# Tensor-engine waits that guard the double-buffered PSUM outputs of the second node transform and of the mix-and-route stage

A Trainium2 kernel in raw Bass, reviewed for correctness before it was run.

## The reference

~~~python
import numpy as np
import jax
import jax.numpy as jnp
def _softmax(x, axis=-1):
    return jax.nn.softmax(x, axis=axis)
def _gelu(x):
    return jax.nn.gelu(x, approximate=True)
def _silu(x):
    return jax.nn.silu(x)
def _sigmoid(x):
    return jax.nn.sigmoid(x)
def _layernorm(x, axis=-1, eps=1e-05):
    m = jnp.mean(x, axis=axis, keepdims=True)
    v = jnp.var(x, axis=axis, keepdims=True)
    return (x - m) / jnp.sqrt(v + eps)
def _scatter_add(tgt, idx, src, axis=0):
    return tgt.at[idx].add(src)
def _segment_sum(src, seg, n):
    return jax.ops.segment_sum(src, seg, n)
kernel_name = 'mk_gnn_ffn_d1_gnn_r8_e6436f'
def setup_inputs(seed: int=0):
    np.random.seed(seed)
    _w = jnp.asarray
    def _rec_inputs():
        import jax
        import jax.numpy as jnp
        _gk = jax.random.key(seed)
        x = -0.000364 + 1 * jax.random.normal(jax.random.fold_in(_gk, 1), (1250, 768), jnp.float32)
        src = jax.random.randint(jax.random.fold_in(_gk, 2), (20000,), 0, 1250, jnp.int32)
        dst = jax.random.randint(jax.random.fold_in(_gk, 3), (20000,), 0, 1250, jnp.int32)
        _o = jnp.argsort(dst, stable=True)
        src = src[_o]
        dst = dst[_o]
        return (x, src, dst)
    x, src, dst = _rec_inputs()
    def _L0_gnn_setup():
        import jax, jax.numpy as jnp
        import numpy as np
        N = 2500
        E_RAND = 40000
        NEG_SLOPE = 0.2
        def gat_layer(x, W, a_src, a_dst, bias, src, dst, heads, out_c, concat):
            n = x.shape[0]
            h = (x @ W).reshape(n, heads, out_c)
            al_s = jnp.einsum('nhc,hc->nh', h, a_src)
            al_d = jnp.einsum('nhc,hc->nh', h, a_dst)
            e = jax.nn.leaky_relu(al_s[src] + al_d[dst], NEG_SLOPE)
            m = jax.ops.segment_max(e, dst, num_segments=n)
            ex = jnp.exp(e - m[dst])
            z = jax.ops.segment_sum(ex, dst, num_segments=n)
            alpha = ex / (z[dst] + 1e-16)
            msg = h[src] * alpha[:, :, None]
            out = jax.ops.segment_sum(msg, dst, num_segments=n)
            out = out.reshape(n, heads * out_c) if concat else out.mean(axis=1)
            return out + bias
        key = jax.random.key(seed)
        ks = jax.random.split(key, 10)
        x = jax.random.normal(ks[0], (N, 768), dtype=jnp.float32)
        src = jax.random.randint(ks[1], (E_RAND,), 0, N)
        dst = jax.random.randint(ks[2], (E_RAND,), 0, N)
        loop = jnp.arange(N)
        edge_index = jnp.stack([jnp.concatenate([src, loop]), jnp.concatenate([dst, loop])])
        s = 1.0 / np.sqrt(768.0)
        W1 = jax.random.normal(ks[3], (768, 768), dtype=jnp.float32) * s
        a_src1 = jax.random.normal(ks[4], (8, 96), dtype=jnp.float32) * 0.1
        a_dst1 = jax.random.normal(ks[5], (8, 96), dtype=jnp.float32) * 0.1
        b1 = jnp.zeros((768,), dtype=jnp.float32)
        W2 = jax.random.normal(ks[6], (768, 768), dtype=jnp.float32) * s
        a_src2 = jax.random.normal(ks[7], (1, 768), dtype=jnp.float32) * 0.1
        a_dst2 = jax.random.normal(ks[8], (1, 768), dtype=jnp.float32) * 0.1
        b2 = jnp.zeros((768,), dtype=jnp.float32)
        return {'x': x, 'edge_index': edge_index, 'W1': W1, 'a_src1': a_src1, 'a_dst1': a_dst1, 'b1': b1, 'W2': W2, 'a_src2': a_src2, 'a_dst2': a_dst2, 'b2': b2}
    _L0_gnn_all = _L0_gnn_setup()
    _L0_gnn_in = {k: v for k, v in _L0_gnn_all.items() if k in ('W1', 'a_src1', 'a_dst1', 'b1', 'W2', 'a_src2', 'a_dst2', 'b2')}
    del _L0_gnn_all
    def _L0_ffn_setup():
        import jax, jax.numpy as jnp
        import numpy as np
        D = 768
        M = 384
        G = 4
        E = 8
        KG = 2
        KE = 4
        EPS = 1e-06
        def _topk_gates(logits, k):
            top, idx = jax.lax.top_k(logits, k)
            gates = jax.nn.softmax(top, axis=-1)
            gates = jnp.where(gates >= EPS, gates, jnp.zeros_like(gates))
            return (gates, idx)
        key = jax.random.key(seed)
        ks = jax.random.split(key, 9)
        x = jax.random.normal(ks[0], (1, 1024, D), dtype=jnp.float32)
        Wg = jax.random.normal(ks[1], (D, G), dtype=jnp.float32) * 0.02
        bg = jax.random.normal(ks[2], (G,), dtype=jnp.float32) * 0.01
        We = jax.random.normal(ks[3], (G, D, E), dtype=jnp.float32) * 0.02
        be = jax.random.normal(ks[4], (G, E), dtype=jnp.float32) * 0.01
        W1 = jax.random.normal(ks[5], (G, E, D, M), dtype=jnp.float32) * 0.02
        b1 = jax.random.normal(ks[6], (G, E, M), dtype=jnp.float32) * 0.01
        W2 = jax.random.normal(ks[7], (G, E, M, D), dtype=jnp.float32) * 0.02
        b2 = jax.random.normal(ks[8], (G, E, D), dtype=jnp.float32) * 0.01
        return {'x': x, 'Wg': Wg, 'bg': bg, 'We': We, 'be': be, 'W1': W1, 'b1': b1, 'W2': W2, 'b2': b2}
    _L0_ffn_all = _L0_ffn_setup()
    _L0_ffn_in = {k: v for k, v in _L0_ffn_all.items() if k in ('Wg', 'bg', 'We', 'be', 'W1', 'b1', 'W2', 'b2')}
    del _L0_ffn_all
    return {'x': x, 'src': src, 'dst': dst, 'L0_gnn_W1': _L0_gnn_in['W1'], 'L0_gnn_a_src1': _L0_gnn_in['a_src1'], 'L0_gnn_a_dst1': _L0_gnn_in['a_dst1'], 'L0_gnn_b1': _L0_gnn_in['b1'], 'L0_gnn_W2': _L0_gnn_in['W2'], 'L0_gnn_a_src2': _L0_gnn_in['a_src2'], 'L0_gnn_a_dst2': _L0_gnn_in['a_dst2'], 'L0_gnn_b2': _L0_gnn_in['b2'], 'L0_ffn_Wg': _L0_ffn_in['Wg'], 'L0_ffn_bg': _L0_ffn_in['bg'], 'L0_ffn_We': _L0_ffn_in['We'], 'L0_ffn_be': _L0_ffn_in['be'], 'L0_ffn_W1': _L0_ffn_in['W1'], 'L0_ffn_b1': _L0_ffn_in['b1'], 'L0_ffn_W2': _L0_ffn_in['W2'], 'L0_ffn_b2': _L0_ffn_in['b2']}
def reference(x, src, dst, L0_gnn_W1, L0_gnn_a_src1, L0_gnn_a_dst1, L0_gnn_b1, L0_gnn_W2, L0_gnn_a_src2, L0_gnn_a_dst2, L0_gnn_b2, L0_ffn_Wg, L0_ffn_bg, L0_ffn_We, L0_ffn_be, L0_ffn_W1, L0_ffn_b1, L0_ffn_W2, L0_ffn_b2):
    import jax
    import jax.numpy as jnp
    def _L0_gnn_ref(x, edge_index, W1, a_src1, a_dst1, b1, W2, a_src2, a_dst2, b2):
        import jax, jax.numpy as jnp
        import numpy as np
        N = 2500
        E_RAND = 40000
        NEG_SLOPE = 0.2
        def gat_layer(x, W, a_src, a_dst, bias, src, dst, heads, out_c, concat):
            n = x.shape[0]
            h = (x @ W).reshape(n, heads, out_c)
            al_s = jnp.einsum('nhc,hc->nh', h, a_src)
            al_d = jnp.einsum('nhc,hc->nh', h, a_dst)
            e = jax.nn.leaky_relu(al_s[src] + al_d[dst], NEG_SLOPE)
            m = jax.ops.segment_max(e, dst, num_segments=n)
            ex = jnp.exp(e - m[dst])
            z = jax.ops.segment_sum(ex, dst, num_segments=n)
            alpha = ex / (z[dst] + 1e-16)
            msg = h[src] * alpha[:, :, None]
            out = jax.ops.segment_sum(msg, dst, num_segments=n)
            out = out.reshape(n, heads * out_c) if concat else out.mean(axis=1)
            return out + bias
        src, dst = (edge_index[0], edge_index[1])
        h = gat_layer(x, W1, a_src1, a_dst1, b1, src, dst, heads=8, out_c=96, concat=True)
        h = jax.nn.elu(h)
        out = gat_layer(h, W2, a_src2, a_dst2, b2, src, dst, heads=1, out_c=768, concat=False)
        return out
    def _L0_ffn_ref(x, Wg, bg, We, be, W1, b1, W2, b2):
        import jax, jax.numpy as jnp
        import numpy as np
        D = 768
        M = 384
        G = 4
        E = 8
        KG = 2
        KE = 4
        EPS = 1e-06
        def _topk_gates(logits, k):
            top, idx = jax.lax.top_k(logits, k)
            gates = jax.nn.softmax(top, axis=-1)
            gates = jnp.where(gates >= EPS, gates, jnp.zeros_like(gates))
            return (gates, idx)
        orig_shape = x.shape
        xf = x.reshape(-1, D)
        glog = xf @ Wg + bg
        ggates, gidx = _topk_gates(glog, KG)
        gw = jnp.einsum('nk,nkg->ng', ggates, jax.nn.one_hot(gidx, G, dtype=xf.dtype))
        elog = jnp.einsum('nd,gde->nge', xf, We) + be
        egates, eidx = _topk_gates(elog, KE)
        ew = jnp.einsum('ngk,ngke->nge', egates, jax.nn.one_hot(eidx, E, dtype=xf.dtype))
        combine = gw[:, :, None] * ew
        y = jnp.zeros_like(xf)
        for g in range(G):
            h = jax.nn.gelu(jnp.einsum('nd,edm->enm', xf, W1[g]) + b1[g][:, None, :], approximate=False)
            o = jnp.einsum('enm,emd->end', h, W2[g]) + b2[g][:, None, :]
            y = y + jnp.einsum('end,ne->nd', o, combine[:, g, :])
        return y.reshape(orig_shape)
    edge_index = jnp.stack([src, dst])
    x = x + _L0_gnn_ref(_layernorm(x, axis=-1), edge_index, L0_gnn_W1, L0_gnn_a_src1, L0_gnn_a_dst1, L0_gnn_b1, L0_gnn_W2, L0_gnn_a_src2, L0_gnn_a_dst2, L0_gnn_b2)
    x = x + _L0_ffn_ref(_layernorm(x, axis=-1)[None], L0_ffn_Wg, L0_ffn_bg, L0_ffn_We, L0_ffn_be, L0_ffn_W1, L0_ffn_b1, L0_ffn_W2, L0_ffn_b2)[0]
    return x
_drawn_inputs = setup_inputs
def setup_inputs(seed=0):
    import zlib
    import numpy as np
    out = dict(_drawn_inputs(seed))
    spreads = {'L0_gnn_b1': (0.0, 0.1), 'L0_gnn_b2': (0.0, 0.1)}
    factors = {'L0_gnn_a_dst2': 3.075,
     'L0_ffn_bg': 26.803,
     'L0_ffn_be': 37.574,
     'L0_ffn_b1': 63.386,
     'L0_ffn_b2': 8.0}
    for name, (base, spread) in spreads.items():
        noise = np.random.default_rng([zlib.crc32(name.encode()), seed]).standard_normal(out[name].shape)
        drawn = base * np.exp(spread * noise) if base else spread * noise
        out[name] = jnp.asarray(drawn.astype(out[name].dtype))
    for name, factor in factors.items():
        out[name] = (out[name] * factor).astype(out[name].dtype)
    return out
~~~

## The kernel before

This version passed the check below.

Parts that the change does not touch are left out, as marked.

~~~python
import concourse.bass as bass
from concourse import mybir
from contextlib import ExitStack
F32 = mybir.dt.float32
F32R = mybir.dt.float32r
BF16 = mybir.dt.bfloat16
I32 = mybir.dt.int32
I16 = mybir.dt.int16
U16 = mybir.dt.uint16
ALU = mybir.AluOpType
ACT = mybir.ActivationFunctionType
AX = mybir.AxisListType
P = 128
N = 1250
NT = -(-N // P)
NP = NT * P
TAIL = N - (NT - 1) * P
D = 768
KD = D // P
HALF = D // 2
EDGES = 20000
EP = -(-EDGES // (2 * P))
ET = 2 * EP
H1 = 8
C1 = D // H1
G = 4
EG = 8
E = G * EG
RC = G + E
TW = D + E
ROWS = NP + P
KG = 2
KE = 4
PAIRS = N * KG * KE
GATE_MIN = 1e-6
MIN_TILES = 1
LEAD = 2
AHEAD = 4
EL = E + AHEAD
LISTED = LEAD + PAIRS // P + 1 + MIN_TILES * E + NT
LIST = LISTED + NT
HID = 384
KH = HID // P
ROW = KD * HID
PIECE = ROW // 3
RING = 4
SLOPE = 0.2
LN_EPS = 1e-5
NOT_A_NEIGHBOUR = -1e30
PARTS = ((0, 512), (512, 512), (1024, 256))
class Shared:
    pass
def semaphore(nc, s, name):
    s.early.append(nc.alloc_semaphore(name=name))
    return s.early[-1]
def node_features(nc, s, x, w1, edge_src, edge_dst, att1):
    with ExitStack() as ctx:
        def sb(name, shape, dt=F32):
            return ctx.enter_context(nc.sbuf_tensor(name, shape, dt))
        def sem(name):
            return semaphore(nc, s, name)
# ... lines 62 to 91 left out
        ps_x = ctx.enter_context(nc.psum_tensor("ps_x", [P, 2, 2, 512], F32))
        ps_al = ctx.enter_context(nc.psum_tensor("ps_al", [P, 3, 512], F32))
        ps_m = ctx.enter_context(nc.psum_tensor("ps_m", [P, 512], F32))
# ... lines 95 to 104 left out
        with nc.Block() as block:
# ... lines 106 to 136 left out
            def _(dve):
                step = [0]
                def then(ins):
                    step[0] += 1
                    ins.then_inc(dve_step, 1)
                    dve.wait_ge(dve_step, step[0])
                nc.vector.memset(tmax[:, :], -1.0)
                then(nc.vector.memset(tmin[:, :], 2.0 * NP))
# ... lines 145 to 193 left out
                with dve.Fori(0, NT) as t:
                    for half in range(2):
                        nc.vector.bn_stats(stats[:, bass.ds(t, 1), half, :],
                                           xs[:, bass.ds(t, 1), half * HALF:(half + 1) * HALF]).then_inc(stat_done, 1)
                dve.wait_ge(stat_done, 2 * NT)
                for t in range(NT):
# ... lines 200 to 298 left out
def transform_and_count(nc, s):
    with ExitStack() as ctx:
        def sb(name, shape, dt=F32):
            return ctx.enter_context(nc.sbuf_tensor(name, shape, dt))
        def sem(name):
            return ctx.enter_context(nc.semaphore(name))
        HOTS = 2
# ... lines 306 to 316 left out
        ps_h = ctx.enter_context(nc.psum_tensor("ps_h", [P, 2, 512], F32))
        ps_c = ctx.enter_context(nc.psum_tensor("ps_c", [P, 3, 512], F32))
        ps_t = ctx.enter_context(nc.psum_tensor("ps_t", [P, 3, 512], F32))
# ... lines 320 to 325 left out
        with nc.Block() as block:
# ... lines 327 to 350 left out
            def _(act):
# ... lines 352 to 354 left out
                with act.Fori(0, NT // 2) as i:
                    for u in range(2):
# ... lines 357 to 367 left out
                        act.wait_ge(h_summed, t + 1)
                        for half in range(2):
                            last = nc.scalar.activation(
                                s.h_ext[:, bass.ds(t, 1), 4 * half:4 * half + 4, 0:C1]
                                .rearrange("p o h c -> p (o h) c"),
                                ps_h[:, half, 0:HALF].rearrange("p (h c) -> p h c", c=C1), ACT.Copy)
                        last.then_inc(h_kept, 1)
                        act.wait_ge(turned, t + 1)
# ... lines 376 to 383 left out
            def _(dve):
# ... lines 385 to 390 left out
                def one_hots(t, u):
# ... lines 392 to 396 left out
                    with dve.Fori(first, end) as e:
# ... lines 398 to 406 left out
                        dve.reg_add(made, made, 1)
                def largest(t, i, u, first=False):
                    dve.wait_ge(counts_kept, t + 2)
                    if not first:
# ... lines 411 to 430 left out
                one_hots(1, 1)
                largest(0, 0, 0, first=True)
                one_hots(2, 0)
                largest(1, 0, 1, first=True)
                with dve.Fori(1, NT // 2 - 1) as i:
                    one_hots(2 * i + 1, 1)
# ... lines 437 to 443 left out
            def _(pe):
# ... lines 445 to 448 left out
                with pe.Fori(0, NT // 2) as i:
                    for u in range(2):
# ... lines 451 to 454 left out
                        for c, (at, width) in enumerate(PARTS):
                            nc.tensor.matmul(ps_c[:, c, 0:width], zeros[:, :], zeros[:, 0:1].broadcast_to([P, width]),
                                             start=True, stop=False)
                        with pe.Fori(first, end) as e:
                            m = pe.snap(made)
                            pe.wait_ge(onehot_made, m + 1)
                            for q in range(2):
                                for c, (at, width) in enumerate(PARTS):
                                    last = nc.tensor.matmul(ps_c[:, c, 0:width], one_dst[:, m % HOTS, q, :],
                                                            one_src[:, m % HOTS, q, at:at + width],
                                                            start=False, stop=False)
                            last.then_inc(onehot_used, 1)
                            pe.reg_add(made, made, 1)
                        for c, (at, width) in enumerate(PARTS):
                            last = nc.tensor.matmul(ps_c[:, c, 0:width], zeros[:, :], zeros[:, 0:1].broadcast_to([P, width]),
                                                    start=False, stop=True)
                        last.then_inc(counted, 1)
                        pe.wait_ge(xlo_made, t + 1)
                        pe.wait_ge(h_kept, t + 2)
                        for half in range(2):
                            at = half * HALF
                            for k in range(KD):
                                hi, lo = (w[:, u, k * P:(k + 1) * P] for w in (xt_hi, xt_lo))
                                for n, (a, b) in enumerate(((hi, s.w1_hi), (hi, s.w1_lo), (lo, s.w1_hi))):
                                    last = nc.tensor.matmul(ps_h[:, half, 0:HALF], a, b[:, k, at:at + HALF],
                                                            start=(k == 0 and n == 0),
                                                            stop=(k == KD - 1 and n == 2))
# ... lines 482 to 488 left out
def attend_by_head(nc, s, bias1):
    with ExitStack() as ctx:
        def sb(name, shape, dt=F32):
            return ctx.enter_context(nc.sbuf_tensor(name, shape, dt))
        def sem(name):
            return ctx.enter_context(nc.semaphore(name))
# ... lines 495 to 510 left out
        ps_o = [ctx.enter_context(nc.psum_tensor(f"ps_o{u}", [P, 3, 512], F32)) for u in range(2)]
        ps_r = ctx.enter_context(nc.psum_tensor("ps_r", [P, 512], F32))
        step, rel_made, rel_turned, rel_kept, rel_out = (sem("c_step"), sem("rel_made_2"), sem("rel_turned"),
                                                         sem("rel_kept"), sem("rel_out"))
        rows_in = [sem("rows_in0"), sem("rows_in1")]
# ... lines 516 to 523 left out
        WID = [512, 512, N - 1024]
        with nc.Block() as block:
# ... lines 526 to 602 left out
            def _(act):
                act.wait_ge(rel_turned, 1)
                for c, (at, width) in enumerate(PARTS):
                    act.wait_ge(rel_turned, c + 1)
                    nc.scalar.activation(rel_rows[:, at:at + width], ps_r[0:16, 0:width],
                                         ACT.Copy).then_inc(rel_kept, 1)
                act.wait_ge(step, 1)
                def keep_out(h, u):
                    act.wait_ge(mixed, (h + 1) * NT + 2)
# ... lines 612 to 620 left out
                def exps(h, i, u, first):
                    act.wait_ge(rows_in[u], 32 * i + 32)
                    for t in range(NT):
# ... lines 624 to 628 left out
                        if t == 2 and not first:
                            keep_out(h - 1, 1 - u)
                def head(h, i, u, first=False, second=False):
                    exps(h, i, u, first)
                    if not first and not second:
                        exp_negative(h - 2)
                head(0, 0, 0, first=True)
                head(1, 0, 1, second=True)
                with act.Fori(1, H1 // 2) as i:
                    for u in range(2):
# ... lines 639 to 643 left out
            def _(dve):
# ... lines 645 to 655 left out
                nc.vector.scalar_tensor_tensor(rel[:, :, 1, :], dst, SLOPE, top[:, 1], ALU.mult, ALU.subtract)
                nc.vector.tensor_scalar(src_small[:, :, :], src, SLOPE, None, ALU.mult).then_inc(step, 1)
                dve.wait_ge(step, 1)
                dve.sem_inc(joined, 2)
                def invert_sums(h, u):
# ... lines 661 to 664 left out
                    nc.vector.reciprocal(z_rows[:, u, :], z_rows[:, u, :]).then_inc(z_done, 1)
                def head(h, u, first=False):
                    for t in range(NT):
                        dve.wait_ge(exped, h * NT + t + 1)
                        nc.vector.scalar_tensor_tensor(ex[:, t % 2, 0:N], ey[:, t % 2, 0:N], 1.0,
                                                       ex[:, t % 2, 0:N], ALU.min, ALU.max).then_inc(step, 1)
                        dve.wait_ge(step, h * NT + t + 2)
                        dve.wait_ge(mixed, h * NT + t + 1)
                        nc.vector.scalar_tensor_tensor(prob[:, t % 2, 0:N], ex[:, t % 2, 0:N], 1.0,
                                                       s.count[:, t, 0:N], ALU.min,
                                                       ALU.mult).then_inc(joined, 1)
                        if t == 6 and not first:
                            invert_sums(h - 1, 1 - u)
                head(0, 0, first=True)
                head(1, 1)
                with dve.Fori(1, H1 // 2) as i:
# ... lines 681 to 697 left out
            def _(pe):
                pe.sem_inc(mixed, 2)
                pe.wait_ge(step, 1)
                for c, (at, width) in enumerate(PARTS):
                    if c:
# ... lines 703 to 706 left out
                    last.then_inc(rel_turned, 1)
                def head(h, u, early=False):
                    pe.wait_ge(head_set, h + 1)
                    if not early:
                        pe.wait_ge(out_kept, h - 1)
                    for t in range(NT):
# ... lines 713 to 717 left out
                        last.then_inc(mixed, 1)
                head(0, 0, early=True)
                head(1, 1, early=True)
                with pe.Fori(1, H1 // 2) as i:
                    for u in range(2):
                        head(2 * i + u, u)
def transform_again(nc, s, w2, att2):
    with ExitStack() as ctx:
        def sb(name, shape, dt=F32):
            return ctx.enter_context(nc.sbuf_tensor(name, shape, dt))
        def sem(name):
            return ctx.enter_context(nc.semaphore(name))
        RAW = 4
# ... lines 731 to 738 left out
        ps = [ctx.enter_context(nc.psum_tensor(f"ps_h2{u}", [P, 2, 512], F32)) for u in range(2)]
        w_in = [sem(f"w2_in{q}") for q in range(RAW)]
        a_in, w_hi, w_lo, ones_set = sem("a2_in"), sem("w2_hi_made"), sem("w2_lo_made"), sem("ones2_set")
        ghi_made, glo_made, summed, h_hi, h_lo, al_made, al_kept = (
            sem("ghi_made"), sem("glo_made"), sem("h2_summed"), sem("h2_hi_made"), sem("h2_lo_made"),
            sem("al2_made"), sem("al2_kept"))
        with nc.Block() as block:
# ... lines 746 to 780 left out
                        nc.scalar.activation(
                            s.h2_hi[:, bass.ds(t, 1), 0:D].rearrange("p o (b d) -> p (o b) d", b=2),
                            ps[u][:, :, 0:HALF], ACT.Copy).then_inc(h_hi, 1)
                        nc.scalar.activation(g_hi[:, u], s.g_t[:, :, bass.ds((t + 2) % NT * P, P)],
                                             ACT.Copy).then_inc(ghi_made, 1)
            @block.vector
            def _(dve):
                for k in range(H1):
                    dve.wait_ge(w_hi, k + 1)
                    nc.vector.tensor_tensor(w2_lo[:, k, :], w2_raw[:, k % RAW, :], w2_hi[:, k, :].bitcast(F32),
                                            ALU.subtract).then_inc(w_lo, 1)
                dve.wait_ge(a_in, 16)
                dve.sem_inc(al_made, 2)
                with dve.Fori(0, NT // 2) as i:
                    for u in range(2):
                        t = 2 * i + u
                        dve.wait_ge(h_hi, t + 3)
                        out = s.h2_lo[:, bass.ds(t, 1), 0:D].rearrange("p o (b d) -> p (o b) d", b=2)
                        hi = s.h2_hi[:, bass.ds(t, 1), 0:D].bitcast(F32).rearrange("p o (b d) -> p (o b) d", b=2)
                        nc.vector.tensor_tensor(out, ps[u][:, :, 0:HALF], hi, ALU.subtract)
                        for a in range(2):
                            last = nc.vector.scalar_tensor_tensor(
                                junk[:, a], ps[u][:, :, 0:HALF], 1.0,
                                att[:, a, :].rearrange("p (b d) -> p b d", b=2),
                                ALU.mult, ALU.mult, accum_out=al_now[:, u, a:a + 1])
                        last.then_inc(al_made, 1)
                        dve.wait_ge(al_made, t + 3)
                        nc.vector.tensor_copy(s.al2_col[:, bass.ds(t, 1), :].rearrange("p o a -> p (o a)"),
                                              al_now[:, u, :]).then_inc(al_kept, 1)
                        dve.wait_ge(al_kept, t + 1)
            @block.tensor
            def _(pe):
                with pe.Fori(0, NT // 2) as i:
                    for u in range(2):
                        t = 2 * i + u
                        pe.wait_ge(glo_made, t + 1)
                        pe.wait_ge(al_made, 2 * i + 2)
                        for half in range(2):
                            at = half * HALF
                            for k in range(H1):
                                hi, lo = g_hi[:, u, k, :], g_lo[:, u, k, :]
                                if half == 0 and u == 0:
                                    pe.wait_ge(w_lo, k + 1)
                                for n, (a, b) in enumerate(((hi, w2_hi), (hi, w2_lo), (lo, w2_hi))):
                                    last = nc.tensor.matmul(ps[u][:, half, 0:HALF], a, b[:, k, at:at + HALF],
                                                            start=(k == 0 and n == 0),
                                                            stop=(k == H1 - 1 and n == 2))
                        last.then_inc(summed, 1)
def attention_again(nc, s):
    with ExitStack() as ctx:
        def sb(name, shape, dt=F32):
            return ctx.enter_context(nc.sbuf_tensor(name, shape, dt))
        def sem(name):
            return ctx.enter_context(nc.semaphore(name))
        MS = NT // 2
        count = sb("count2", [P, NT, NP], U16)
        mask = sb("mask2", [P, MS, NP], BF16)
        al_rows = sb("al2_rows", [2, NP])
        junk = sb("junk3", [P, 2, NP], BF16)
        best = sb("best2", [P, NT])
        top = sb("top2", [P, 2, NT])
        rel = sb("rel2", [P, NT, 2])
        rel_rows = sb("rel2_rows", [2, NP])
        small = sb("small2", [P, NT])
        ex = sb("ex2", [P, 2, NP])
        ey = sb("ey2", [P, 2, NP])
        ps = ctx.enter_context(nc.psum_tensor("ps_rows", [P, 3, 512], F32))
        ps_all = ctx.enter_context(nc.psum_tensor("ps_all", [P, 3, 512], F32))
        count_in, al_turned, al_kept, al_spread = (sem("count_in"), sem("al2_turned"), sem("al2_rows_kept"),
                                                   sem("al2_spread"))
        mask_in = [sem(f"mask2_in{q}") for q in range(MS)]
        maxed, step, rel_turned, rel_kept, rel_spread = (sem("max2"), sem("e_step"), sem("rel2_turned"),
                                                         sem("rel2_kept"), sem("rel2_spread"))
        everywhere = [rows[:, :, :].rearrange("p a n -> p (a n)")[:, 0:NP] for rows in (ps_all, ps)]
        exped, joined, made = sem("exped2"), sem("joined2"), sem("made2")
        with nc.Block() as block:
# ... lines 857 to 865 left out
            def _(pe):
# ... lines 867 to 872 left out
                def spread(rows, a, to):
                    for c, (at, width) in enumerate(PARTS):
                        last = nc.tensor.matmul(to[:, c, 0:width], s.ident[0:2, a:a + 1].broadcast_to([2, P]),
                                                rows[:, at:at + width], start=True, stop=True)
                    return last
                turn(s.al2_col, al_turned)
                pe.wait_ge(al_kept, 3)
                spread(al_rows, 0, ps_all).then_inc(al_spread, 1)
                pe.wait_ge(step, 5)
                turn(rel, rel_turned)
                pe.wait_ge(rel_kept, 3)
# ... lines 884 to 900 left out
            def _(dve):
                n = [0]
                def then(ins):
                    n[0] += 1
                    ins.then_inc(step, 1)
                    dve.wait_ge(step, n[0])
                dve.wait_ge(al_spread, 1)
                for t in range(NT):
# ... lines 909 to 931 left out
def mix_and_route(nc, s, x, bias2, wg, we, bg, be):
    with ExitStack() as ctx:
        def sb(name, shape, dt=F32):
            return ctx.enter_context(nc.sbuf_tensor(name, shape, dt))
        def sem(name):
            return ctx.enter_context(nc.semaphore(name))
# ... lines 938 to 955 left out
        ps_o = [ctx.enter_context(nc.psum_tensor(f"ps_mix{u}", [P, 2, 512], F32)) for u in range(2)]
        ps_x = ctx.enter_context(nc.psum_tensor("ps_xf", [P, 2, 512], F32))
        ps_l = ctx.enter_context(nc.psum_tensor("ps_logit", [P, 512], F32))
# ... lines 959 to 961 left out
        phi_made, plo_made, mixed, x_biased, z_step = (sem("phi_made"), sem("plo_made"), sem("mixed2"),
                                                       sem("x_biased"), sem("z_step"))
        x2_made, stat, var_made, rooted, xf_made = (sem("x2_made"), sem("stat2"), sem("var_made"),
                                                    sem("rooted"), sem("xf_made"))
        turned, xft_kept, logged, logits_kept = sem("xf_turned"), sem("xft_kept"), sem("logged"), sem("logits_kept")
# ... lines 967 to 969 left out
        with nc.Block() as block:
            @block.sync
            def _(sp):
# ... lines 973 to 981 left out
                def out(t, i, u):
                    sp.wait_ge(x2_made, t + 1)
                    sp.dma_start(s.sum_dram.ap()[bass.ds(t * P, P), :], x2[:, u, :]).then_inc(x2_out[u], 16)
                    sp.wait_ge(xf_made, t + 1)
                    sp.dma_start(s.table.ap()[bass.ds(t * P, P), 0:D], xf[:, u, :]).then_inc(xf_out[u], 16)
                with sp.Fori(0, NT // 2 - 1) as i:
                    for u in range(2):
                        t = 2 * i + u
                        sp.wait_ge(x2_made, t + 1)
                        sp.dma_start(x_in_t[:, u, :], x[bass.ds((t + 2) * P, P), :]).then_inc(x_in[u], 16)
                        out(t, i, u)
# ... lines 993 to 1031 left out
            def _(dve):
# ... lines 1033 to 1060 left out
                dve.wait_ge(consts, 3)
                def normalize(t, i, u, first=False):
                    dve.wait_ge(mixed, t + 1)
                    then(nc.vector.tensor_scalar(zi[:, u, 0:1], ps_o[u][:, 1, D - W2H:D - W2H + 1], 1e-16,
# ... lines 1065 to 1071 left out
                    nc.vector.scalar_tensor_tensor(x2[:, u, W2H:D], ps_o[u][:, 1, 0:D - W2H], zi[:, u, 1:2],
                                                   x_in_t[:, u, W2H:D], ALU.mult,
                                                   ALU.add).then_inc(x2_made, 1)
                    dve.wait_ge(x2_made, t + 1)
                    nc.vector.bn_stats(stats[:, u, 0, :], x2[:, u, 0:HALF])
                    then(nc.vector.bn_stats(stats[:, u, 1, :], x2[:, u, HALF:D]))
                    then(nc.vector.bn_aggr(mv[:, u, :], stats[:, u, :, :].rearrange("p a b -> p (a b)")))
                    nc.vector.tensor_scalar(veps[:, u, :], mv[:, u, 1:2], LN_EPS, None,
                                            ALU.add).then_inc(var_made, 1)
                    dve.wait_ge(rooted, t + 1)
                    if not first:
                        dve.wait_ge(xf_out[u], 16 * i)
                    nc.vector.tensor_scalar(xf[:, u, :], x2[:, u, :], mv[:, u, 0:1], rstd[:, u, :],
                                            ALU.subtract, ALU.mult).then_inc(xf_made, 1)
                    dve.wait_ge(phi_made, t + 3)
                    low_at[0] = (t + 2) % NT * P
                    split(u)
                def logits(t):
                    dve.wait_ge(logged, t + 1)
                    nc.vector.tensor_tensor(s.gl[:, bass.ds(t, 1), :].rearrange("p o g -> p (o g)"),
                                            ps_l[:, 0:G], br[:, 0:G], ALU.add)
                    nc.vector.tensor_tensor(s.el[:, bass.ds(t, 1), :].rearrange("p o g -> p (o g)"),
                                            ps_l[:, G:RC], br[:, G:RC], ALU.add).then_inc(logits_kept, 1)
                    dve.wait_ge(logits_kept, t + 1)
                    rank_experts(t)
                normalize(0, 0, 0, first=True)
                normalize(1, 0, 1, first=True)
                logits(0)
                with dve.Fori(1, NT // 2) as i:
                    for u in range(2):
                        normalize(2 * i + u, i, u)
                        logits(2 * i + u - 1)
                logits(NT - 1)
            @block.tensor
            def _(pe):
                pe.wait_ge(wr_in, 16 * (1 + G))
                def mix(i, u, half, first=False):
                    if not first:
                        pe.wait_ge(x2_made, 2 * i)
                    at = half * W2H
                    for k in range(NT):
                        hi, lo = p_hi[:, u, k, :], p_lo[:, u, k, :]
                        for n, (a, b) in enumerate(((hi, s.h2_hi), (hi, s.h2_lo), (lo, s.h2_hi))):
                            last = nc.tensor.matmul(ps_o[u][:, half, 0:W2H], a, b[:, k, at:at + W2H],
                                                    start=(k == 0 and n == 0),
                                                    stop=(k == NT - 1 and n == 2))
                    if half == 1:
                        last.then_inc(mixed, 1)
                def turn(t, u, first=False):
                    pe.wait_ge(xf_made, t + 1)
                    if not first:
                        pe.wait_ge(xft_kept, t)
                    for k in range(KD):
                        last = nc.tensor.transpose(ps_x[:, k // 3, (k % 3) * P:(k % 3 + 1) * P],
                                                   xf[:, u, k * P:(k + 1) * P], s.ident[:, :])
                    last.then_inc(turned, 1)
                def route(t, u, first=False):
                    pe.wait_ge(xft_kept, t + 1)
                    if not first:
                        pe.wait_ge(logits_kept, t)
                    for k in range(KD):
                        last = nc.tensor.matmul(ps_l[:, 0:RC], xf_t[:, u, k, :], wr[:, k, :],
                                                start=(k == 0), stop=(k == KD - 1))
                    last.then_inc(logged, 1)
                def step(t, i, u, first=False, second=False):
                    pe.wait_ge(plo_made, t + 1)
                    mix(i, u, 0, first or second)
                    if not first:
                        turn(t - 1, 1 - u, second)
                    mix(i, u, 1, first or second)
                    if not first:
                        route(t - 1, 1 - u, second)
                step(0, 0, 0, first=True)
                step(1, 0, 1, second=True)
                with pe.Fori(1, NT // 2) as i:
                    for u in range(2):
                        step(2 * i + u, i, u)
                turn(NT - 1, 1)
                route(NT - 1, 1)
def match_rows(nc, s, e):
    wide = [P, NT, P]
    nc.vector.tensor_copy(s.token_now[:, :, :], s.token[:, :, bass.ds(e, 1), :, :]
                          .rearrange("p t o b a -> p t (o b a)"))
    return nc.vector.tensor_tensor(s.one_row[:, :, :], s.lane[:, :].unsqueeze(1).broadcast_to(wide),
                                   s.row_at[:, :, bass.ds(e, 1)].broadcast_to(wide), ALU.is_equal)
def list_tokens(nc, s, ps):
    for t in range(NT):
        last = nc.tensor.matmul(ps[:, 0:2 * NT], s.one_row[:, t, :],
                                s.token_now[:, t, :], start=(t == 0), stop=(t == NT - 1))
    return last
def sum_list(nc, s, ps):
    return nc.vector.tensor_reduce(s.found[:, 0], ps[:, 0:2 * NT].rearrange("p (b a) -> p a b", b=2),
                                   AX.X, ALU.add)
def mark_padding(nc, s):
    return nc.vector.tensor_scalar(s.found[:, 1], s.found[:, 0], 0.0, s.pad_at[:, :], ALU.is_equal, ALU.mult)
def keep_list(nc, s, start):
    return nc.vector.scalar_tensor_tensor(s.list_i[:, bass.ds(start, NT)], s.found[:, 0], -1.0, s.found[:, 1],
                                          ALU.add, ALU.add)
def plan_experts(nc, s, w1, b1, w2, b2):
    with ExitStack() as ctx:
        def sb(name, shape, dt=F32):
            return ctx.enter_context(nc.sbuf_tensor(name, shape, dt))
        def sem(name):
            return ctx.enter_context(nc.semaphore(name))
        before_b = sb("g_before_b", [P, G, G], BF16)
        before = sb("g_before", [P, G, G])
        g_ahead = sb("g_ahead", [P, NT, G, G], BF16)
        g_tied = sb("g_tied", [P, NT, G, G], BF16)
        sel = sb("sel", [P, NT * G, EG])
        g_rank = sb("g_rank", [P, NT, G])
        g_sel = sb("g_sel", [P, NT, G])
        peak = sb("peak", [P, NT * G])
        g_peak = sb("g_peak", [P, NT])
# ... lines 1185 to 1212 left out
        ps_p = ctx.enter_context(nc.psum_tensor("ps_place", [P, 512], F32))
        ps_n = ctx.enter_context(nc.psum_tensor("ps_counts", [P, 512], F32))
        ps_t = ctx.enter_context(nc.psum_tensor("ps_gates_t", [P, 3, 512], F32))
        ps_l = ctx.enter_context(nc.psum_tensor("ps_list", [P, 512], F32))
        consts, step, shifted, exped = sem("g_consts"), sem("g_step"), sem("g_shifted"), sem("g_exped")
        routed, chosen_set, placed = sem("routed"), sem("chosen_set"), sem("placed")
        turned, kept, out_done = sem("gates_turned"), sem("gates_kept"), sem("tab_out")
        rows_made, listed, values_made = sem("rows_made"), sem("listed"), sem("values")
        b2_in = sem("b2_in")
        with nc.Block() as block:
# ... lines 1223 to 1269 left out
            def _(dve):
                n = [0]
                def then(ins):
                    n[0] += 1
                    ins.then_inc(step, 1)
                    dve.wait_ge(step, n[0])
                el = s.el[:, :, :].rearrange("p t (g e) -> p (t g) e", g=G)
                gl = s.gl[:, :, :]
# ... lines 1278 to 1381 left out
            def _(pe):
                pe.wait_ge(chosen_set, 1)
                nc.tensor.matmul(ps_n[:, 0:E], ones_b[:, :], passed_b[:, NT, :], start=True, stop=True)
                nc.tensor.matmul(ps_p[:, 0:NT * E], upper_b[:, :], chosen_b[:, :, :].rearrange("p t e -> p (t e)"),
                                 start=True, stop=False)
                nc.tensor.matmul(ps_p[:, 0:NT * E], ones_b[:, :],
                                 passed_b[:, 0:NT, :].rearrange("p t e -> p (t e)"),
                                 start=False, stop=True).then_inc(placed, 1)
                pe.wait_ge(routed, 1)
                for c, (at, width) in enumerate(PARTS):
# ... lines 1392 to 1410 left out
def run_experts(nc, s, w1, b1, w2):
    with ExitStack() as ctx:
        def sb(name, shape, dt=F32):
            return ctx.enter_context(nc.sbuf_tensor(name, shape, dt))
        def sem(name):
            return ctx.enter_context(nc.semaphore(name))
# ... lines 1417 to 1428 left out
        ps_h = ctx.enter_context(nc.psum_tensor("ps_h_2", [P, 512], F32))
        ps_x = ctx.enter_context(nc.psum_tensor("ps_xt", [P, 2, 512], F32))
        ps_y = ctx.enter_context(nc.psum_tensor("ps_y", [P, 2, 512], F32))
        ps_t = ctx.enter_context(nc.psum_tensor("ps_ht", [P, 512], F32))
        ps_l = ctx.enter_context(nc.psum_tensor("ps_lists", [P, 512], F32))
# ... lines 1434 to 1445 left out
        def over_tiles(eng, name, tile, alone=None):
            count = eng.alloc_register(name)
            eng.reg_mov(count, 0)
            def one(e, which, start=False, last=False):
                k = eng.snap(count)
                tile(k, e, which, start, last)
                eng.reg_add(count, count, 1)
            def expert(e, start=False, last=False):
                one(e, 0, start, last)
                tiles = tiles_of(eng, e)
# ... lines 1456 to 1463 left out
                else:
                    with eng.If(tiles > 1):
                        with eng.Fori(1, tiles):
                            one(e, 2)
            expert(0, start=True)
            with eng.Fori(1, E - 1) as e:
                expert(e)
            expert(E - 1, last=True)
            return eng.snap(count)
        with nc.Block() as block:
# ... lines 1474 to 1510 left out
            def _(pool):
                def gather(k):
# ... lines 1513 to 1517 left out
                    nc.gpsimd.indirect_dma_start(rows[:, :], None, s.table.ap(),
                                                 bass.IndirectOffsetOnAxis(index[:, 0:1], 0),
                                                 bounds_check=ROWS - 1).then_inc(gathered, 16)
                def add(k, start=False):
                    pool.wait_ge(y_made, k + 1)
                    if not start:
# ... lines 1524 to 1665 left out
            def _(pe):
# ... lines 1667 to 1672 left out
                def down(k, u):
                    pe.wait_ge(h_lo_made, k)
                    pe.wait_ge(y_made, k + 1)
                    for half in range(2):
                        for c in range(KH):
                            at = c * D + half * HALF
                            hi, lo = ht_hi[:, c, :], ht_lo[:, c, :]
                            for n, (a, b) in enumerate(((hi, w2_hi), (hi, w2_lo), (lo, w2_hi))):
                                last = nc.tensor.matmul(ps_y[:, half, 0:HALF], a,
                                                        b[:, bass.ds(u, 1), at:at + HALF]
                                                        .rearrange("p o d -> p (o d)"),
# ... lines 1684 to 1721 left out
def finish(nc, s, out):
    with ExitStack() as ctx:
        def sb(name, shape, dt=F32):
            return ctx.enter_context(nc.sbuf_tensor(name, shape, dt))
        def sem(name):
            return ctx.enter_context(nc.semaphore(name))
        total = sb("total_rows", [P, NT, D])
        ps = [ctx.enter_context(nc.psum_tensor(f"ps_bias{u}", [P, 2, 512], F32)) for u in range(2)]
# ... lines 1730 to 1733 left out
        with nc.Block() as block:
# ... lines 1735 to 1745 left out
            def _(pe):
                for t in range(NT):
                    if t >= 2:
                        pe.wait_ge(added, t - 1)
                    for half in range(2):
                        parts = ((s.gates_hi, s.b2_hi), (s.gates_hi, s.b2_lo), (s.gates_lo, s.b2_hi))
                        for n, (a, b) in enumerate(parts):
# ... lines 1753 to 1763 left out
def program(nc, x, edge_src, edge_dst, w1, att1, bias1, w2, att2, bias2, wg, we, bg, be, ew1, eb1, ew2, eb2, out):
    s = Shared()
    s.early = []
    with ExitStack() as ctx:
        def sb(name, shape, dt=F32, where=ctx, side="left"):
            return where.enter_context(nc.sbuf_tensor(name, shape, dt, side=side))
        s.al_dram = nc.dram_tensor("al_dram", [2 * H1, NP], F32)
        s.mask_dram = nc.dram_tensor("mask_dram", [NT, P, NP], BF16)
        s.rel_dram = nc.dram_tensor("rel_dram", [2 * H1, NP], F32)
        s.z_dram = nc.dram_tensor("z_dram", [H1, N], F32)
        s.zi_dram = nc.dram_tensor("zi_dram", [H1, N], F32)
        s.count_dram = nc.dram_tensor("count_dram", [P, NT, NP], U16)
        s.sum_dram = nc.dram_tensor("sum_dram", [ROWS, D], F32)
        s.table = nc.dram_tensor("table", [ROWS, TW], F32)
# ... lines 1778 to 1811 left out
        with ExitStack() as routing:
# ... lines 1813 to 1829 left out
            s.w1_in, s.w2_in, s.b1_in = (routing.enter_context(nc.semaphore(name))
# ... lines 1831 to 1834 left out
def kernel(**inputs):
# ... lines 1836 to 1870 left out
    args = [nc.dram_tensor(name, value.shape, mybir.dt.from_np(value.dtype), kind="ExternalInput").ap()
            for name, value in laid.items()]
    out = nc.dram_tensor("out_nodes", (N, D), F32, kind="ExternalOutput")
# ... lines 1874 to 1877 left out
~~~

## The change

Both stages accumulate each node tile into one of two PSUM buffers chosen by the parity of the tile. The tensor engine waited once per pair of tiles, so the even tile was held until the tile just before it had been evacuated. The change states each wait per tile: a buffer may be refilled once the tile two back has left it. This lets the even tile's matmuls overlap the vector engine's work on the preceding odd tile, as the odd tile's already do.

~~~diff
--- before.py
+++ after.py
@@ -813,9 +813,9 @@
                 with pe.Fori(0, NT // 2) as i:
                     for u in range(2):
                         t = 2 * i + u
                         pe.wait_ge(glo_made, t + 1)
-                        pe.wait_ge(al_made, 2 * i + 2)
+                        pe.wait_ge(al_made, t + 1)
                         for half in range(2):
                             at = half * HALF
                             for k in range(H1):
                                 hi, lo = g_hi[:, u, k, :], g_lo[:, u, k, :]
@@ -1104,11 +1104,11 @@
                 logits(NT - 1)
             @block.tensor
             def _(pe):
                 pe.wait_ge(wr_in, 16 * (1 + G))
-                def mix(i, u, half, first=False):
+                def mix(t, u, half, first=False):
                     if not first:
-                        pe.wait_ge(x2_made, 2 * i)
+                        pe.wait_ge(x2_made, t - 1)
                     at = half * W2H
                     for k in range(NT):
                         hi, lo = p_hi[:, u, k, :], p_lo[:, u, k, :]
                         for n, (a, b) in enumerate(((hi, s.h2_hi), (hi, s.h2_lo), (lo, s.h2_hi))):
@@ -1132,21 +1132,21 @@
                     for k in range(KD):
                         last = nc.tensor.matmul(ps_l[:, 0:RC], xf_t[:, u, k, :], wr[:, k, :],
                                                 start=(k == 0), stop=(k == KD - 1))
                     last.then_inc(logged, 1)
-                def step(t, i, u, first=False, second=False):
+                def step(t, u, first=False, second=False):
                     pe.wait_ge(plo_made, t + 1)
-                    mix(i, u, 0, first or second)
+                    mix(t, u, 0, first or second)
                     if not first:
                         turn(t - 1, 1 - u, second)
-                    mix(i, u, 1, first or second)
+                    mix(t, u, 1, first or second)
                     if not first:
                         route(t - 1, 1 - u, second)
-                step(0, 0, 0, first=True)
-                step(1, 0, 1, second=True)
+                step(0, 0, first=True)
+                step(1, 1, second=True)
                 with pe.Fori(1, NT // 2) as i:
                     for u in range(2):
-                        step(2 * i + u, i, u)
+                        step(2 * i + u, u)
                 turn(NT - 1, 1)
                 route(NT - 1, 1)
 def match_rows(nc, s, e):
     wide = [P, NT, P]
~~~

## The check

The check is the build for the chip, then a run in the instruction-level simulator with its race detector on. The run must end, and the outputs must be finite and agree with the reference within bounds. The ways it can end:

A. it passes
B. a data race: two accesses to the same memory (SBUF, PSUM or DRAM) that nothing orders, a PSUM bank conflict among them
C. a semaphore race: a wait that different increments can meet, or an increment or clear that is not ordered with a wait and can change what the wait sees
D. deadlock or hang: instructions wait on each other for ever, whether the build finds the cycle, the simulator stops, or the run times out
E. NaN or inf turns up in an output or on the way
F. wrong values: finite, but they differ from the reference by more than the check allows
G. a read of memory that was never written or still holds another tile's data, or an access out of bounds
H. the build refuses the kernel: no space, an operand or instruction that the hardware rules do not allow, or a check of the builder such as low-precision accumulation
I. the chip stops the program with an error

## The review, before the run

The change only weakens waits, and only for even tiles. For odd `t = 2*i + 1`, `2*i + 2` equals `t + 1` and `2*i` equals `t - 1`, so odd tiles are unchanged. The question is whether the even tile lost an order it needed.

**`transform_again`, PSUM `ps[u]`.** PE writes it. ACT reads it for `h2_hi`, and DVE reads it for `h2_lo` and the two attention sums.
- `al_made` starts with `dve.sem_inc(al_made, 2)` and gains one per tile, on the last of the three DVE readers. After tile t it stands at t+3.
- Tile t reuses the buffer of tile t-2, whose release value is t+1. That is exactly the new wait.
- With numbers: t=2 waits for 3, which is tile 0 done. t=8 waits for 9, which is tile 6 done. Tiles 0 and 1 wait for 1 and 2, both met by the initial increment.
- ACT's read of tile t-2 is covered, because DVE passed `dve.wait_ge(h_hi, t + 3)` for that tile before the reads that raise `al_made`.
- A wait for 1 met by a jump from 0 to 2 already occurs in `attend_by_head`, with `pe.sem_inc(mixed, 2)` against `dve.wait_ge(mixed, h * NT + t + 1)`.
- All the `al_made` increments shown come from DVE, so no second producer can satisfy the count early.

**Bank overlap.** PE may now write `ps[0]` while ACT and DVE still read `ps[1]`. Each is `[P, 2, 512]` fp32, which is two whole 2 KiB banks, so they share none. By the Trainium skill's PSUM page a collision needs the same bank and quadrant. The mirror overlap was already allowed for odd tiles.

**`g_hi`, `g_lo`, `w2_lo`.** PE still waits `glo_made >= t + 1` and `w_lo >= k + 1`. ACT refills `g_hi[:, u]` for t+2 after its `h2_hi` copy of tile t, which needs tile t's sums complete. An earlier PE start does not alter that. The exact ACT wait is in omitted lines, but it already had to hold for odd tiles.

**`mix_and_route`, PSUM `ps_o[u]`.** DVE's last read of `ps_o[u]` carries `x2_made`, which is t+1 after tile t. Reuse by tile t needs (t-2)+1 = t-1, the new wait.
- t=2 waits for 1 and t=3 waits for 2. Tiles 0 and 1 skip the wait through `first or second`.
- The earlier read of half 0 precedes the signalling instruction on DVE, and odd tiles already relied on this.
- `plo_made >= t + 1` is a second guard. The low part for tile t is split at the end of `normalize(t-2)`, after DVE itself waits for that tile's `x2_made`.

**How far PE can now run ahead.** Between the halves of `mix`, `turn(t - 1, ...)` waits `xf_made >= t`, which implies tile t-1 has left `ps_o[1-u]`. Only half 0 of an even tile can now start before that, into its own bank. `mixed` is still raised after that point, so refills of `p_hi` and `p_lo` keep their order.

**`ps_x` and `ps_l`.** These keep `xft_kept`, `xf_made` and `logits_kept`. None of them leaned on the removed slack.

**Calls and expressions.** Every visible call of `mix` and `step` has the new argument list, and `step(1, 1, second=True)` passes u=1. `t - 1` on a loop value follows existing use such as `pe.wait_ge(out_kept, h - 1)`. NT is 10, so the pair loops cover all tiles.

**Deadlock.** The thresholds are lower or equal and the increments are untouched, so no new cycle can form.

**Numerics and memory.** Operands, start and stop flags, shapes and summation order are the same, so values, build limits and initialised memory are unaffected.

The place that deserves least trust is the even tile of `transform_again`, where the margin is now exact and part of ACT's code is not shown. The odd tile ran with the same exact margin in the passing version, over symmetric buffers, which closes it.

Chances: A 95%, B 2%, C 1%, D 0.5%, E 0.2%, F 0.6%, G 0.2%, H 0.4%, I 0.1%.

Forecast: A.

## The result

The version passed the check.

## Which parts matter

Each of these was run through the same check:

- the change without its part at lines 817 to 817 (from `pe.wait_ge(al_made, 2 * i + 2)`) of the kernel before: passed the check
- the change without its part at lines 1108 to 1110 (from `def mix(i, u, half, first=False):`) of the kernel before: deadlocked ("DeadlockException: Deadlock detected! / simulate(): machine quiescent with 44 timeline(s) still parked — deadlock: /   core 0 I-3723: parked on SemWait { wait: SyncWait { sync_type: semaphore, id: 188, ant_name: Some("var_made"), wait_mode: sem_ge_reg, wait_value: None, wait_reg: Some("Pool_tmp_3720") }, receive_overhead_ns: 35 }")
- the change without its part at lines 1136 to 1148 (from `def step(t, i, u, first=False, second=False):`) of the kernel before: passed the check

## Why

The change alters only how early the tensor engine may start an even tile. For odd `t = 2*i + 1`, the old `2*i + 2` and `2*i` already equal the new `t + 1` and `t - 1`.

**`ps[u]` in `transform_again`.** DVE runs `dve.sem_inc(al_made, 2)` before its tile loop and then adds one per tile on its last PSUM read. After tile t the count is t+3. Tile t reuses the buffer of tile t-2, whose release value is t+1, and `pe.wait_ge(al_made, t + 1)` asks for exactly that. ACT's read of tile t-2 is covered too, because DVE passes `dve.wait_ge(h_hi, t + 3)` for each tile before its own reads.

One less, `al_made >= t`, would be met once tile t-3 was done. PE could then write `ps[u]` while DVE still read tile t-2. That is not run. The run that kept the old wait here also passed, so the second stage's edits do not need this one. It says nothing of a weaker wait.

**Two buffers.** PE may now fill `ps[0]` while `ps[1]` is read. Each is `[P, 2, 512]` fp32, two whole banks, so they do not meet in a bank.

**`ps_o[u]` in `mix_and_route`.** DVE's last read of tile t-2 carries `x2_made`, which then stands at t-1, the new wait.

The run without the `step` edit bears on how much that wait carries. There `step` still calls `mix(i, u, 0, first or second)`, but the new `mix` takes its first argument for t. The wait becomes `x2_made >= i - 1`: 0 for tiles 2 and 3, and 3 for tiles 8 and 9, where 7 and 8 are the release values. It passed, race detector included. So, at least there, something else orders the buffer.

One such chain is printed whole. `step` for tile t-1 calls `turn` for tile t-2, whose `pe.wait_ge(xf_made, t + 1)` asks there for t-1. DVE raises that count in `normalize` for tile t-2, after `dve.wait_ge(x2_made, t + 1)`, so PE has waited for the buffer's release before it reaches tile t.

A second candidate is `pe.wait_ge(plo_made, t + 1)`. The low part of tile t is split at the end of `normalize` for tile t-2, behind `dve.wait_ge(x2_made, t + 1)`, which for that tile asks for t-1. The increment of `plo_made` is among the lines left out, so this second chain is an inference.

**The slip that breaks it.** Without the `mix` edit, `step` passes t into `pe.wait_ge(x2_made, 2 * i)`, so tile t waits for 2t. In PE's code, `step` for tile 2 comes first in the loop, before tile 3. At its first `mix` PE waits for `x2_made >= 4`, which DVE raises in `normalize` for tile 3.

In DVE's code, `normalize` for tile 2 comes before tile 3, and opens with `dve.wait_ge(mixed, t + 1)`, here 3. PE raises that third `mixed` in half 1 of tile 2, after the wait where it is stopped. `x2_made` stays at 2, and the two wait for each other.

The tool names a wait on `var_made`. DVE raises that in `normalize` after the stopped place, so the parked waiter is most likely a victim; its code is left out.

**Not settled.** No run weakens `al_made`, or removes `x2_made` altogether. Whether the change saves time is not shown.

## On a chip

The pass leaves open the real relative speed of PE, ACT and DVE, which now work on neighbouring PSUM buffers at once; by the Trainium skill's PSUM page different banks do not collide, and the code gives each buffer whole banks. Each release also rests on the last DVE read's increment covering the earlier reads of the same tile, which is taken here from code order on one in-order engine. Nothing shown was run on a chip.

## The review in hindsight

The forecast was right. The deciding step was the count: "Tile t reuses the buffer of tile t-2, whose release value is t+1. That is exactly the new wait", with the matching t-1 for `x2_made`, and the remark that odd tiles had already run with the same margin.

It also saw that "`plo_made >= t + 1` is a second guard". The run with `x2_made` weakened to `i - 1` passed, in line with that. The review stopped short of saying that the `x2_made` wait might then be redundant, which its own remark that `turn` waits `xf_made >= t`, and the printed order inside `normalize`, suggest. That does not touch the verdict.

Its line on calls, "Every visible call of `mix` and `step` has the new argument list", closed the one slip that a run above turned into a deadlock: one side of the renamed argument changed without the other.

## What to carry to other kernels

When a wait is restated from per pair to per tile, write the release value of the buffer's previous user, initial increments included, and compare it with the new threshold for each parity. When a helper's argument changes meaning, check definition and callers together: here one half of the edit deadlocked at a doubled threshold, while the other half passed with waits below the release values. A pass with a weakened wait suggests that another chain orders the buffer, so find that chain in the code before relying on either.
